# A change to a kernel

A Trainium2 kernel in raw Bass. Each change is traced through the code before it is run; then its result is given, and at the end why.

## The kernel

This version passes the check below. Parts that the changes do not touch are left out, as marked.

~~~python
import concourse.bass as bass
from concourse import mybir
from contextlib import ExitStack
class Chain:
    def __init__(self, engine, sem, base=0):
        self.engine, self.sem, self.base, self.n = engine, sem, base, 0
    def link(self, instruction):
        self.n += 1
        instruction.then_inc(self.sem, 1)
        self.engine.wait_ge(self.sem, self.base + self.n)
def reuse(engine, sem, n):
    if not (isinstance(n, int) and n == 0):
        engine.wait_ge(sem, n)
def at(k, each, offset):
    return k * each + offset
def wait_at(engine, sem, k, each, offset):
    if not isinstance(k, int) or k * each + offset > 0:
        engine.wait_ge(sem, k * each + offset)
def loop_halves(engine, first, end, turn):
    rounds = (end - first) // 2
    with engine.Fori(0, rounds) as k:
        for u in (0, 1):
            turn(k * 2 + (first + u), (first + u) % 2, k + (first + u) // 2)
    for i in range(first + 2 * rounds, end):
        turn(i, i % 2, i // 2)
def gnn_kernel(nc, x, src, dst, edge, W1, b1, g1, be1, W2, b2, g2, be2, W3, b3, eps1, out):
# ... lines 27 to 31 left out
    AX = mybir.AxisListType.X
    ds = bass.ds
    P = 128
    NODES, D = x.shape
    EDGES = edge.shape[0]
    EPS = 1e-5
    TG = 5
    EG = TG * P
    S = 5
    G = EDGES // EG
    SB = G // S
    WIN = 48
    NW = -(-NODES // WIN)
    HC = TG * D
    NP = 125
# ... lines 47 to 49 left out
    PT = S * CT
# ... lines 51 to 53 left out
    BODY = 4 * S
# ... lines 55 to 57 left out
    edge_v = edge.rearrange("(g p j) c -> g p j c", p=P, j=TG)
    src_v = src.rearrange("(sb n) -> sb n", sb=SB)
    dst_v = dst.rearrange("(sb n) -> sb n", sb=SB)
    first_v = dst.rearrange("(o g n) -> o g n", o=1, n=EG)[:, :, 0]
    x_v = x.rearrange("(p t) c -> p t c", p=NP)
    out_v = out.rearrange("(p t) c -> p (t c)", p=NP)
    h_dram = nc.dram_tensor("h_scratch", (G, D, EG), fp32, kind="Internal").ap()
    x1_dram = nc.dram_tensor("x1_scratch", (NODES, D), fp32, kind="Internal").ap()
    counts_dram = nc.dram_tensor("counts_scratch", (NODES,), fp32, kind="Internal").ap()
    shares_dram = nc.dram_tensor("shares_scratch", (NODES,), fp32, kind="Internal").ap()
    x1_v = x1_dram.rearrange("(p t) c -> p (t c)", p=NP)
    def col(v):
        return v.rearrange("(a b) -> a b", b=1)
    ctx = ExitStack()
    with ctx:
        def sb(where, name, shape, dt=fp32):
            return where.enter_context(nc.sbuf_tensor(name, shape, dt))
        in_use = []
        def sem(name):
            in_use.append(nc.alloc_semaphore(name))
            return in_use[-1]
        def sems(name):
            return [sem(f"{name}{s}") for s in range(S)]
        def clear_semaphores():
            nc.clear_and_free_semaphores(list(in_use))
            nc.all_engine_barrier()
            in_use.clear()
        steps = ctx.enter_context(nc.semaphore("steps"))
        def carry_wait(engine):
            engine.sem_inc(steps, 1)
        gathered_x = [ctx.enter_context(nc.semaphore(f"gathered_x{s}")) for s in range(2 * S)]
        gathered_x1 = [ctx.enter_context(nc.semaphore(f"gathered_x1{s}")) for s in range(2 * S)]
        gathered_general = ctx.enter_context(nc.semaphore("gathered_general"))
        table = sb(ctx, "table", [P, NODES + WIN])
        x_nodes = sb(ctx, "x_nodes", [NP, NT * D])
        src_idx = sb(ctx, "src_idx", [P, (SB + 1) * S * TG], int32)
        rel5 = sb(ctx, "rel5", [P, G, TG])
        base_all = sb(ctx, "base_all", [P, G])
        base_row = sb(ctx, "base_row", [1, SB, 8], int32)
        idx_ring = sb(ctx, "idx_ring", [P, S, TG], int32)
        ident = sb(ctx, "ident", [P, P])
        halves = sb(ctx, "halves", [P, P])
        window = sb(ctx, "window", [P, WIN])
        flag = sb(ctx, "flag", [1, 1], int32)
        W1_sb = sb(ctx, "W1_sb", [2 * D, D])
        W2_sb = sb(ctx, "W2_sb", [2 * D, D])
        W3T = sb(ctx, "W3T", [2 * D, D])
        b1c = sb(ctx, "b1c", [P, 1])
        g1c = sb(ctx, "g1c", [P, 1])
        be1c = sb(ctx, "be1c", [P, 1])
        b2c = sb(ctx, "b2c", [D, 1])
        g2c = sb(ctx, "g2c", [D, 1])
        be2c = sb(ctx, "be2c", [D, 1])
        b3c = sb(ctx, "b3c", [D, 1])
        eps_c = sb(ctx, "eps_c", [P, 1])
        scale_col = sb(ctx, "scale_col", [P, 1])
        shift_col = sb(ctx, "shift_col", [P, 1])
        scale2 = sb(ctx, "scale2", [D, 1])
        shift2 = sb(ctx, "shift2", [D, 1])
        epsP = sb(ctx, "epsP", [P, 1])
        PS = ctx.enter_context(nc.psum_tensor("PS", [P, 8, 512], fp32))
        def banks(first, n, parts, cols):
            return PS[0:parts, first:first + n, :].rearrange("p b c -> p (b c)")[:, 0:cols]
        x3 = x_nodes[:, :].rearrange("p (t c) -> p t c", c=D)
        table_t = table[:, 0:NODES].rearrange("f (p t) -> f t p", t=NT)
        idx_flat = idx_ring[:, :, :].rearrange("p s j -> p (s j)")
        window_regs = [nc.vector.alloc_register(f"window_reg{s}") for s in range(S)]
        pair_regs = [[nc.vector.alloc_register(f"window_reg_{two}_{s}") for s in range(S)] for two in range(2)]
        def pair_windows(dve, two):
            return [dve.snap(reg, min_val=0, max_val=NODES - 1) for reg in pair_regs[two]]
        def load_pair_windows(dve, i, two):
            dve.load(pair_regs[two], base_row[0:1, ds(i, 1), 0:S].rearrange("o a q -> o (a q)"))
            return pair_windows(dve, two)
        def all_bodies(engine, body):
            body(0, BODY)
            with engine.Fori(1, BODIES) as k:
                body(k, BODY)
            body(BODIES, G - BODIES * BODY)
        def load_windows(dve, i):
            dve.load(window_regs, base_row[0:1, ds(i, 1), 0:S].rearrange("o a q -> o (a q)"))
        def windows_of_turn(dve):
            return [dve.snap(reg, min_val=0, max_val=NODES - 1) for reg in window_regs]
        def index_tiles(rows):
            return rows[:, :].bitcast(fp32).rearrange("sb (q p j) -> sb q j p", q=S, j=TG)
        def turn_indices(pe, n, q, tiles, put):
            for j in range(TG):
                to = banks(2 * (n % 2), 2, P, TG * P)[:, j * P:j * P + SB]
                last = nc.tensor.transpose(to, tiles[:, q, j, :], ident[0:SB, 0:SB])
            last.then_inc(put, 1)
# ... lines 147 to 155 left out
        with ExitStack() as here:
# ... lines 157 to 162 left out
            with ExitStack() as prep:
# ... lines 164 to 173 left out
                with nc.Block() as block:
                    @block.sync
                    def _(sp):
                        sp.dma_start(src_rows[:, :], src_v).then_inc(s_src, 16)
                        sp.dma_start(dst_rows[:, :], dst_v).then_inc(s_dst, 16)
                        sp.dma_start(base_in[:, :], first_v, allow_slow_non_contiguous=True).then_inc(s_first, 16)
                        sp.dma_start(x_nodes[:, :], x_v.rearrange("p t c -> p (t c)")).then_inc(s_x, 16)
                    @block.scalar
                    def _(act):
                        for to, of in ((W3_sb[:, 0, :], W3), (W3_sb[:, 1, :], W3), (W1_sb[:, :], W1),
                                       (b1c[0:D, :], col(b1)), (b1c[D:P, :], col(b1)),
                                       (g1c[0:D, :], col(g1)), (g1c[D:P, :], col(g1)),
                                       (be1c[0:D, :], col(be1)), (be1c[D:P, :], col(be1)),
                                       (W2_sb[:, :], W2), (b2c[:, :], col(b2)), (g2c[:, :], col(g2)),
                                       (be2c[:, :], col(be2)), (b3c[:, :], col(b3)),
                                       (eps_c[:, :], eps1.partition_broadcast(P))):
                            act.dma_start(to, of).then_inc(s_w, 16)
                    @block.gpsimd
                    def _(pool):
                        nc.gpsimd.memset(ident[:, :], 0.0).then_inc(s_zero, 1)
# ... lines 194 to 204 left out
                        nc.gpsimd.tensor_copy(window[:, :], iota_i[:, :]).then_inc(s_const, 1)
                        nc.gpsimd.memset(table[:, 0:TABLE_POOL], 0.0)
                    @block.tensor
                    def _(pe):
                        pe.wait_ge(s_ident, 1)
                        for q in range(S):
                            pe.wait_ge(src_float, q + 1)
                            if q >= 2:
                                pe.wait_ge(pieces_taken, q - 1)
                            turn_indices(pe, q, q, index_tiles(src_rows), pieces_put)
                    @block.vector
                    def _(dve):
                        nc.vector.memset(table[:, TABLE_POOL:], 0.0)
                        dve.wait_ge(s_src, 16)
                        for q in range(S):
                            part = src_rows[:, q * EG:(q + 1) * EG]
                            nc.vector.tensor_copy(part.bitcast(fp32), part).then_inc(src_float, 1)
                        dve.wait_ge(s_const, 1)
                        for q in range(S):
                            dve.wait_ge(pieces_put, q + 1)
                            take_indices(q, q, src_idx[:, 0:G * TG]).then_inc(pieces_taken, 1)
                        dve.wait_ge(pieces_taken, S)
                        nc.vector.tensor_copy(idx_flat, src_idx[:, 0:S * TG])
# ... lines 228 to 231 left out
            RING = 2 * S
# ... lines 233 to 241 left out
            hot = sb(here, "hot_a", [P, 5, 2, TG, WIN], bf16)
# ... lines 243 to 252 left out
            hot_ready = sem("a_hot_ready")
            count_added = sem("count_added")
            e_loaded = [sem(f"e_loaded{r}") for r in range(RING)]
            gathered = gathered_x
# ... lines 257 to 269 left out
            with nc.Block() as block:
                @block.sync
                def _(sp):
                    def body(k, slots):
                        for s in range(slots):
                            wait_at(sp, rows_done, k, BODY, s + 1 - RING)
                            sp.dma_start(Z[:, s % RING, :, D:2 * D], edge_v[at(k, BODY, s)]).then_inc(e_loaded[s % RING], 16)
                    all_bodies(sp, body)
                    sp.wait_ge(s_x, 16)
                @block.gpsimd
                def _(pool):
                    for g in range(G):
                        r = g % RING
                        if g >= RING:
                            pool.wait_ge(rows_done, g + 1 - RING)
                            carry_wait(pool)
                        for j in range(TG):
                            n = g * TG + j
                            nc.gpsimd.indirect_dma_start(
                                out=Z[:, r, j, 0:D], out_offset=None, in_=x,
                                in_offset=bass.IndirectOffsetOnAxis(ap=src_idx[:, n:n + 1], axis=0)
                            ).then_inc(gathered[r], 16)
                @block.tensor
                def _(pe):
# ... lines 294 to 299 left out
                    for c in range(0, G, 512):
                        n = min(512, G - c)
                        last = nc.tensor.matmul(PS[:, 4 + c // 512, 0:n], ones_row[:, :],
                                                base_f[0:1, c:c + n], start=True, stop=True)
                    last.then_inc(base_put, 1)
                    pe.wait_ge(s_w, 16 * WEIGHTS)
                    nc.tensor.transpose(PS[:, 6, 0:D], W3_sb[:, :, :].rearrange("o a i -> o (a i)"),
                                        ident[0:D, 0:D]).then_inc(w3_put, 1)
# ... lines 308 to 311 left out
                    def turn_rows(k, s):
                        r = s % RING
                        wait_at(pe, zt_taken, k, BODY, s - 1)
                        pe.wait_ge(e_loaded[r], at(k, 32, 16 * (s // RING) + 16))
                        pe.wait_ge(gathered[r], at(k, 32 * TG, 16 * TG * (s // RING) + 16 * TG))
                        for j in range(TG):
                            last = nc.tensor.transpose(banks(2 * (s % 2), 2, P, EG)[:, j * P:(j + 1) * P],
                                                       Z[:, r, j, :], ident[:, :])
                        last.then_inc(rows_done, 1)
                    def dense(k, s, alone):
                        q, ab = s // 2, s % 2
                        bank = 4 + 2 * (q % 2)
                        pe.wait_ge(zt_taken, at(k, BODY, s + 1))
# ... lines 325 to 332 left out
                        pe.wait_ge(hot_ready, at(k, BODY, s + 1))
                        for j in range(TG):
                            last = nc.tensor.matmul(PS[0:D, bank + ab, HC:HC + WIN], ones_bf[:, :],
                                                    hot[:, q % 5, ab, j, :], start=(j == 0), stop=(j == TG - 1))
                        last.then_inc(dense_done, 1)
                    def body(k, slots):
                        for s in range(slots):
                            if not (slots < BODY and s == slots - 1):
                                turn_rows(k, s + 1)
                            dense(k, s, slots < BODY and s == slots - 1)
# ... lines 343 to 353 left out
                def _(act):
                    def store(k, q):
                        act.wait_ge(h_ready, at(k, 10, q + 1))
                        act.dma_start(h_dram[ds(at(k, BODY, 2 * q), 2)].rearrange("g f c -> (g f) c"),
                                      h_ring[:, q % 5, :]).then_inc(h_stored[q % 5], 16)
                    def body(k, slots):
                        for s in range(slots):
                            act.wait_ge(rows_done, at(k, BODY, s + 1))
                            wait_at(act, dense_done, k, BODY, s - 1)
                            act.activation(ZT[:, s % 2, :], banks(2 * (s % 2), 2, P, EG), ACT.Copy).then_inc(zt_taken, 1)
                            if s % 2 == 1 and not (isinstance(k, int) and k == 0 and s == 1):
                                store(k, s // 2 - 1)
# ... lines 366 to 374 left out
                def _(dve):
# ... lines 376 to 396 left out
                    nc.vector.tensor_tensor(bad[:, :], most[:, :], least[:, :], ALU.add).then_inc(bad_ready, 1)
                    for c in (0, D):
                        last = nc.vector.tensor_tensor(halves[:, c:c + D], ident[:, 0:D], ident[:, D:P], ALU.add)
# ... lines 400 to 407 left out
                    def one_hot(k, s):
                        wait_at(dve, dense_done, k, BODY, s + 1 - 10)
                        nc.vector.tensor_tensor(
                            hot[:, s // 2 % 5, s % 2, :, :], window[:, :].unsqueeze(1).to_broadcast([P, TG, WIN]),
                            rel5[:, ds(at(k, BODY, s), 1), :].rearrange("p g t -> p (g t)").unsqueeze(2)
                            .to_broadcast([P, TG, WIN]), ALU.is_equal).then_inc(hot_ready, 1)
                    def count(k, s, firsts):
                        wait_at(dve, count_added, k, BODY, s)
                        nc.vector.tensor_tensor(table[0:D, ds(firsts[s % S], WIN)], table[0:D, ds(firsts[s % S], WIN)],
                                                PS[0:D, 4 + s % 4, HC:HC + WIN], ALU.add).then_inc(count_added, 1)
                    def pair(k, q, firsts):
                        bank = 4 + 2 * (q % 2)
                        dve.wait_ge(dense_done, at(k, BODY, 2 * q + 2))
                        for c in range(2):
                            nc.vector.bn_stats(stats[:, ds(at(k, 120, 12 * q + 6 * c), 6)],
                                               PS[:, bank + c, 0:HC]).then_inc(stats_done, 1)
# ... lines 424 to 426 left out
                        nc.vector.tensor_scalar(h_ring[:, q % 5, :].rearrange("p (c e) -> p c e", c=2),
                                                PS[:, bank:bank + 2, 0:HC], b1c[:, :], None,
                                                ALU.add).then_inc(h_ready, 1)
                    def body(k, slots):
                        firsts = {}
# ... lines 432 to 438 left out
                        if slots < BODY:
# ... lines 440 to 442 left out
                            nc.vector.bn_stats(stats[:, 6 * (G - 1):6 * G], PS[:, bank, 0:HC]).then_inc(stats_done, 1)
                            count(k, 2 * q, firsts[0])
                            dve.wait_ge(h_stored[q % 5], 32 * k)
                            nc.vector.tensor_scalar(h_ring[0:D, q % 5, :].rearrange("p (c e) -> p c e", c=2),
                                                    PS[0:D, bank:bank + 2, 0:HC], b1c[0:D, :], None,
                                                    ALU.add).then_inc(h_ready, 1)
# ... lines 449 to 468 left out
        def pass_b(here):
            hT = sb(here, "hT", [P, 5, EG])
            mT = sb(here, "mT", [P, 5, EG])
            msg = sb(here, "msg", [P, 5, TG, 2, D])
            hot = sb(here, "hot", [P, 5, 2, TG, WIN])
# ... lines 474 to 478 left out
            hot_ready = sem("hot_ready")
            summed = sem("summed")
            added = sem("added")
# ... lines 482 to 485 left out
            with nc.Block() as block:
                @block.sync
                def _(sp):
                    def body(k, slots):
                        for q in range(slots // 2):
                            wait_at(sp, silu_done, k, 10, q + 1 - 5)
                            sp.dma_start(hT[:, q % 5, :], h_dram[ds(at(k, BODY, 2 * q), 2)].rearrange("g f c -> (g f) c")
                                         ).then_inc(h_loaded[q % 5], 16)
                    all_bodies(sp, body)
                    sp.wait_ge(silu_done, PAIRS + 1 - 5)
                    sp.dma_start(hT[0:D, 2, :], h_dram[G - 1]).then_inc(h_loaded[2], 16)
                @block.scalar
                def _(act):
# ... lines 499 to 508 left out
                    def body(k, slots):
                        for q in range(slots // 2):
                            silu(k, q + 1, D if slots < BODY and q + 1 == slots // 2 else P)
                            take(k, q, 2)
                        if slots < BODY:
                            take(k, slots // 2, 1)
# ... lines 515 to 517 left out
                def _(pe):
                    def turn_rows(k, q, parts):
# ... lines 520 to 522 left out
                        for j in range(TG):
                            by_act = int(j >= DVE_TILES)
                            n = j - by_act * DVE_TILES
                            last = nc.tensor.transpose(PS[:, 2 * (q % 2) + by_act, n * P:n * P + parts],
                                                       mT[0:parts, q % 5, j * P:(j + 1) * P], ident[0:parts, 0:parts])
                        last.then_inc(turned, 1)
                    def segment_sum(k, q, ab):
                        for j in range(TG):
                            last = nc.tensor.matmul(PS[D:P, 4 + 2 * (q % 2) + ab, 0:WIN], msg[:, q % 5, j, ab, :],
                                                    hot[:, q % 5, ab, j, :], start=(j == 0), stop=(j == TG - 1))
                        last.then_inc(summed, 1)
                    def body(k, slots):
# ... lines 535 to 551 left out
                def _(dve):
                    def one_hot(k, q, slots):
                        wait_at(dve, summed, k, BODY, 2 * q + 2 - 10)
                        nc.vector.tensor_tensor(
                            hot[:, q % 5, 0:slots, :, :].rearrange("p g t w -> p (g t) w"),
                            window[:, :].unsqueeze(1).to_broadcast([P, slots * TG, WIN]),
                            rel5[:, ds(at(k, BODY, 2 * q), slots), :].rearrange("p g t -> p (g t)").unsqueeze(2)
                            .to_broadcast([P, slots * TG, WIN]), ALU.is_equal).then_inc(hot_ready, 1)
# ... lines 560 to 564 left out
                    def add(k, s, firsts):
                        dve.wait_ge(summed, at(k, BODY, s + 1))
                        wait_at(dve, added, k, BODY, s)
                        first = firsts[s // S][s % S]
                        nc.vector.tensor_tensor(table[D:P, ds(first, WIN)], table[D:P, ds(first, WIN)],
                                                PS[D:P, 4 + s % 4, 0:WIN], ALU.add).then_inc(added, 1)
                    def body(k, slots):
                        firsts = {} if isinstance(k, int) and k == 0 else {-1: pair_windows(dve, 1)}
# ... lines 573 to 597 left out
        with ExitStack() as here:
            h_slot = sb(here, "h_slot", [D, EG])
            silu_slot = sb(here, "silu_slot", [D, EG])
            msg = sb(here, "msg_g", [P, TG, 2 * D])
            hot = sb(here, "hot_g", [P, TG, WIN])
# ... lines 603 to 606 left out
            msg_ready = sem("gb_msg_ready")
            hot_ready = sem("gb_hot_ready")
            summed = sem("gb_summed")
            added = sem("gb_added")
# ... lines 611 to 613 left out
            with nc.Block() as block:
                @block.sync
                def _(sp):
                    with sp.If(sp.value_load(flag[0:1, 0:1], min_val=0, max_val=1) > 0):
                        with sp.Fori(0, G) as g:
                            sp.wait_ge(silu_done, g + 1)
                            sp.dma_start(h_slot[:, :], h_dram[g]).then_inc(h_in, 16)
                @block.scalar
                def _(act):
                    with act.If(act.value_load(flag[0:1, 0:1], min_val=0, max_val=1) > 0):
                        act.sem_inc(silu_done, 1)
                        with act.Fori(0, G) as g:
                            act.wait_ge(h_in, g * 16 + 16)
                            act.wait_ge(turned, g + 1)
                            act.activation(silu_slot[:, :], h_slot[:, :], ACT.Silu, bias=shift_col[0:D, :],
                                           scale=scale_col[0:D, :]).then_inc(silu_done, 1)
                @block.tensor
                def _(pe):
                    with pe.If(pe.value_load(flag[0:1, 0:1], min_val=0, max_val=1) > 0):
                        pe.wait_ge(ones_set, 1)
                        pe.sem_inc(turned, 1)
                        pe.sem_inc(summed, 1)
                        with pe.Fori(0, G) as g:
                            pe.wait_ge(silu_done, g + 2)
                            pe.wait_ge(msg_ready, g + 1)
                            carry_wait(pe)
                            for j in range(TG):
                                last = nc.tensor.transpose(PS[:, 2, j * D:(j + 1) * D],
                                                           silu_slot[:, j * P:(j + 1) * P], ident[0:D, 0:D])
                            last.then_inc(turned, 1)
                            pe.wait_ge(msg_ready, g + 2)
                            carry_wait(pe)
                            with pe.Fori(0, NW) as w:
                                pe.wait_ge(hot_ready, g * NW + w + 1)
                                pe.wait_ge(added, g * NW + w + 1)
                                for j in range(TG):
                                    last = nc.tensor.matmul(PS[:, 1, 0:WIN], msg[:, j, :], hot[:, j, :],
                                                            start=(j == 0), stop=(j == TG - 1))
                                last.then_inc(summed, 1)
                @block.vector
                def _(dve):
                    with dve.If(dve.value_load(flag[0:1, 0:1], min_val=0, max_val=1) > 0):
                        nc.vector.memset(msg[:, :, 0:D], 1.0).then_inc(ones_set, 1)
                        dve.sem_inc(added, 1)
                        dve.sem_inc(moved_on, 1)
                        dve.sem_inc(msg_ready, 1)
                        with dve.Fori(0, G) as g:
                            chain = Chain(dve, gb_chain, g * 6)
                            dve.wait_ge(turned, g + 2)
                            nc.vector.tensor_copy(msg[:, :, D:2 * D],
                                                  PS[:, 2, 0:HC].rearrange("p (t c) -> p t c", c=D)
                                                  ).then_inc(msg_ready, 1)
# ... lines 666 to 669 left out
                            with dve.Fori(0, NW) as w:
                                dve.wait_ge(summed, g * NW + w + 1)
                                dve.wait_ge(moved_on, g * NW + w + 1)
                                nc.vector.tensor_tensor(
                                    hot[:, :, :], window[:, :].unsqueeze(1).to_broadcast([P, TG, WIN]),
                                    cur[:, 0, :].unsqueeze(2).to_broadcast([P, TG, WIN]),
                                    ALU.is_equal).then_inc(hot_ready, 1)
                                dve.wait_ge(hot_ready, g * NW + w + 1)
                                nc.vector.tensor_scalar(cur[:, 0, :], cur[:, 0, :], -float(WIN), None,
                                                        ALU.add).then_inc(moved_on, 1)
                                dve.wait_ge(summed, g * NW + w + 2)
                                dve.wait_ge(added, g * NW + w + 1)
                                nc.vector.tensor_tensor(table[:, ds(w * WIN, WIN)], table[:, ds(w * WIN, WIN)],
                                                        PS[:, 1, 0:WIN], ALU.add).then_inc(added, 1)
        wide_z = [NP, PT, D]
        def norm_sems(name):
            return {n: sem(f"{name}_{n}") for n in ("z_ready", "chain", "centered", "squared", "var_ready",
                                                    "root_done")}
        def norm_vector(dve, turned, sm, square, mean, var):
            def moment(i):
                dve.wait_ge(sm["squared"], i + 1)
                carry_wait(dve)
                nc.vector.reduce_sum(var[:, ds(i * PT, PT)], square[:, :, :], AX).then_inc(sm["var_ready"], 1)
            def turn(i):
# ... lines 694 to 696 left out
                nc.vector.tensor_tensor(z, z, banks(0, 3, NP, PT * D).rearrange("p (t c) -> p t c", c=D),
                                        ALU.add).then_inc(sm["z_ready"], 1)
# ... lines 699 to 713 left out
        def norm_act(act, sm, square, var, activations):
            def squares(i):
# ... lines 716 to 718 left out
                act.activation(square[:, :, :], x3[:, ds(i * PT, PT), :], ACT.Square).then_inc(sm["squared"], 1)
# ... lines 720 to 729 left out
        def norm_turn_back(pe, i, s, sm, act_ring, act_ready, act_turned):
# ... lines 731 to 734 left out
            for t in range(CT):
                n = s * CT + t
                last = nc.tensor.transpose(banks(0, 3, NP, PT * D)[:, n * D:(n + 1) * D],
                                           act_ring[:, s, t * NP:(t + 1) * NP], ident[0:D, 0:D])
            last.then_inc(act_turned[s], 1)
        clear_semaphores()
        with ExitStack() as here:
# ... lines 742 to 786 left out
            with nc.Block() as block:
                @block.sync
                def _(sp):
# ... lines 790 to 797 left out
                    def turn(i, half, n):
                        for s in range(S):
                            sp.wait_ge(x1_ready[s], i + 1)
                            sp.dma_start(x1_v[:, ds((i * S + s) * (CT * D), CT * D)],
                                         x1_tiles(half, s, 0, CT).rearrange("p t c -> p (t c)")
                                         ).then_inc(x1_stored[half][s], 16)
# ... lines 804 to 809 left out
                def _(pool):
                    pool.dma_start(counts_dram.rearrange("(o n) -> o n", o=1), table[0:1, 0:NODES]).then_inc(counts_out, 16)
# ... lines 812 to 826 left out
                def _(pe):
                    def turn(i):
                        for s in range(S):
# ... lines 830 to 832 left out
                            for u in range(2):
                                last = nc.tensor.transpose(PS[:, s, u * NP:(u + 1) * NP],
                                                           x_ring[:, s, 2 * u:2 * u + 2, :].rearrange("p t c -> p (t c)"),
                                                           ident[0:NP, 0:NP])
                            last.then_inc(x_turned[s], 1)
# ... lines 838 to 862 left out
                    def turn(i, half, n):
                        for s in range(S):
# ... lines 865 to 867 left out
                            for u in range(2):
                                last = nc.tensor.transpose(PS[:, s, u * NP:(u + 1) * NP],
                                                           x1_tiles(half, s, 2 * u, 2 * u + 2)
                                                           .rearrange("p t c -> p (t c)"), ident[0:NP, 0:NP])
                            last.then_inc(x1_turned[s], 1)
# ... lines 873 to 875 left out
                def _(act):
# ... lines 877 to 886 left out
                    def turn(i):
                        for s in range(S):
                            act.wait_ge(h2_put, i * S + s + 1)
                            carry_wait(act)
                            act.activation(table_t[0:D, ds((i * S + s) * CT, CT), :],
# ... lines 892 to 899 left out
                    def silu(i):
                        for s in range(S):
                            reuse(act, act_turned[s], i)
                            carry_wait(act)
                            act.activation(act_ring[:, s, :].rearrange("f (t p) -> f t p", t=CT),
                                           table_t[0:D, ds((i * S + s) * CT, CT), :], ACT.Silu,
# ... lines 906 to 918 left out
                def _(dve):
                    chain = Chain(dve, count_chain)
                    nc.vector.tensor_scalar(eps1c[:, :], eps_c[:, :], 1.0, None, ALU.add)
# ... lines 922 to 924 left out
                    for n in range(3):
                        sums = table[D:P, n * QUARTER:(n + 1) * QUARTER]
                        dve.wait_ge(shares_in[n], 16)
                        nc.vector.tensor_tensor(sums, sums, shares[D:P, n, :], ALU.mult).then_inc(means_done, 1)
                    def turn(i):
                        for s in range(S):
                            k = i * S + s
                            dve.wait_ge(h2_ready, k + 1)
                            nc.vector.bn_stats(stats[:, ds(k * 6, 6)], table_t[0:D, ds(k * CT, CT), :]
# ... lines 934 to 936 left out
                        turn(i)
                    dve.wait_ge(h2_stats, CHUNKS)
                    nc.vector.bn_aggr(moments[:, :], stats[:, :]).then_inc(var2_in, 1)
                    dve.wait_ge(root2, 1)
                    chain = Chain(dve, n_chain)
                    chain.link(nc.vector.reciprocal(root[:, :], root[:, :]))
                    chain.link(nc.vector.tensor_tensor(scale2[:, :], root[:, :], g2c[:, :], ALU.mult))
                    chain.link(nc.vector.tensor_tensor(root[:, :], moments[:, 0:1], scale2[:, :], ALU.mult))
                    nc.vector.tensor_tensor(shift2[:, :], be2c[:, :], root[:, :], ALU.subtract).then_inc(bn2_ready, 1)
                    norm_vector(dve, act_turned, norm_n, square, mean_z, var_z)
                    def turn(i, half, n):
                        for s in range(S):
                            tiles = ds((i * S + s) * CT, CT)
                            if not isinstance(i, int) or i >= 2:
                                dve.wait_ge(x1_turned[s], i - 1)
                                dve.wait_ge(x1_stored[half][s], n * 16)
                            nc.vector.tensor_tensor(x1_tiles(half, s, 0, CT), x3[:, tiles, :],
                                                    var_z[:, tiles].unsqueeze(2).to_broadcast([NP, CT, D]),
                                                    ALU.mult).then_inc(x1_ready[s], 1)
                            if s - 2 in ODD_BY_DVE:
                                dve.wait_ge(x1_turned[s - 2], i + 1)
                                nc.vector.tensor_scalar(x_rows(i, s - 2, 1), x_put(s - 2, 1), eps1c[D:P, :], None,
                                                        ALU.mult).then_inc(x1T_ready[s - 2], 1)
                    turn(0, 0, 0)
                    turn(1, 1, 0)
# ... lines 962 to 1063 stand in the diff
            X = sb(here, "X_g", [P, TG, D])
            msg = sb(here, "msg_h", [P, TG, D])
            hot = sb(here, "hot_h", [P, TG, WIN])
            cur = sb(here, "cur_h", [P, 2, TG])
            e_in = sem("gc_e_in")
            idx_in = sem("gc_idx_in")
            rows_in = gathered_general
            sum_in = sem("gc_sum_in")
            msg_ready = sem("gc_msg_ready")
            hot_ready = sem("gc_hot_ready")
            summed = sem("gc_summed")
            added = sem("gc_added")
            moved_on = sem("gc_moved_on")
            gc_chain = sem("gc_chain")
            with nc.Block() as block:
                @block.sync
                def _(sp):
                    with sp.If(sp.value_load(flag[0:1, 0:1], min_val=0, max_val=1) > 0):
                        with sp.Fori(0, G) as g:
                            sp.wait_ge(msg_ready, g + 1)
                            sp.dma_start(E[:, :, :], edge_v[g]).then_inc(e_in, 16)
                @block.gpsimd
                def _(pool):
                    with pool.If(pool.value_load(flag[0:1, 0:1], min_val=0, max_val=1) > 0):
                        with pool.Fori(0, G) as g:
                            pool.wait_ge(idx_in, g + 1)
                            carry_wait(pool)
                            for j in range(TG):
                                nc.gpsimd.indirect_dma_start(
                                    out=X[:, j, :], out_offset=None, in_=x1_dram,
                                    in_offset=bass.IndirectOffsetOnAxis(ap=idx_ring[:, 0, j:j + 1], axis=0)
                                ).then_inc(rows_in, 16)
                @block.scalar
                def _(act):
                    with act.If(act.value_load(flag[0:1, 0:1], min_val=0, max_val=1) > 0):
                        act.sem_inc(msg_ready, 1)
                        with act.Fori(0, G) as g:
                            act.wait_ge(sum_in, g + 1)
                            act.wait_ge(added, g * NW + 1)
                            act.activation(msg[:, :, :], E[:, :, :], ACT.Relu).then_inc(msg_ready, 1)
                @block.tensor
                def _(pe):
                    with pe.If(pe.value_load(flag[0:1, 0:1], min_val=0, max_val=1) > 0):
                        pe.sem_inc(summed, 1)
                        with pe.Fori(0, G) as g:
                            pe.wait_ge(msg_ready, g + 2)
                            carry_wait(pe)
                            with pe.Fori(0, NW) as w:
                                pe.wait_ge(hot_ready, g * NW + w + 1)
                                pe.wait_ge(added, g * NW + w + 1)
                                for j in range(TG):
                                    last = nc.tensor.matmul(PS[D:P, 1, 0:WIN], msg[:, j, :], hot[:, j, :],
                                                            start=(j == 0), stop=(j == TG - 1))
                                last.then_inc(summed, 1)
                @block.vector
                def _(dve):
                    with dve.If(dve.value_load(flag[0:1, 0:1], min_val=0, max_val=1) > 0):
                        dve.sem_inc(added, 1)
                        dve.sem_inc(moved_on, 1)
                        with dve.Fori(0, G) as g:
                            nc.vector.tensor_copy(idx_ring[:, 0, :], src_idx[:, ds(g * TG, TG)]).then_inc(idx_in, 1)
                            dve.wait_ge(e_in, g * 16 + 16)
                            dve.wait_ge(rows_in, g * (16 * TG) + 16 * TG)
                            nc.vector.tensor_tensor(E[:, :, :], X[:, :, :], E[:, :, :], ALU.add).then_inc(sum_in, 1)
                            chain = Chain(dve, gc_chain, g * 6)
                            dve.wait_ge(moved_on, g * NW + 1)
                            outside(dve, chain, cur, rel5[:, ds(g, 1), :].rearrange("p a t -> p (a t)"),
                                    base_all[:, ds(g, 1)], P)
                            carry_wait(dve)
                            with dve.Fori(0, NW) as w:
                                dve.wait_ge(summed, g * NW + w + 1)
                                dve.wait_ge(moved_on, g * NW + w + 1)
                                nc.vector.tensor_tensor(
                                    hot[:, :, :], window[:, :].unsqueeze(1).to_broadcast([P, TG, WIN]),
                                    cur[:, 0, :].unsqueeze(2).to_broadcast([P, TG, WIN]),
                                    ALU.is_equal).then_inc(hot_ready, 1)
                                dve.wait_ge(hot_ready, g * NW + w + 1)
                                nc.vector.tensor_scalar(cur[:, 0, :], cur[:, 0, :], -float(WIN), None,
                                                        ALU.add).then_inc(moved_on, 1)
                                dve.wait_ge(summed, g * NW + w + 2)
                                dve.wait_ge(added, g * NW + w + 1)
                                nc.vector.tensor_tensor(table[D:P, ds(w * WIN, WIN)], table[D:P, ds(w * WIN, WIN)],
                                                        PS[D:P, 1, 0:WIN], ALU.add).then_inc(added, 1)
        clear_semaphores()
        with ExitStack() as here:
# ... lines 1149 to 1158 left out
            with nc.Block() as block:
                @block.sync
                def _(sp):
                    def turn(i):
                        sp.wait_ge(y_ready, i + 1)
                        sp.dma_start(out_v[:, ds(i * (PT * D), PT * D)],
                                     x_nodes[:, ds(i * (PT * D), PT * D)]).then_inc(y_stored, 16)
                    turn(0)
                    with sp.Fori(1, PIECES) as i:
                        turn(i)
                    sp.wait_ge(y_stored, 16 * PIECES)
                @block.tensor
                def _(pe):
# ... lines 1172 to 1190 left out
                def _(act):
                    def relu(i):
                        for s in range(S):
                            act.wait_ge(lin_put[s], i + 1)
                            reuse(act, act_turned[s], i)
                            act.activation(act_ring[:, s, :], PS[0:D, 3 + s, 0:CN], ACT.Relu,
                                           bias=b3c[:, :]).then_inc(act_ready[s], 1)
                    norm_act(act, norm_o, square, var_z, relu)
                @block.vector
                def _(dve):
                    norm_vector(dve, act_turned, norm_o, square, mean_z, var_z)
                    def turn(i):
                        y = x3[:, ds(i * PT, PT), :]
                        nc.vector.tensor_tensor(y, y, var_z[:, ds(i * PT, PT)].unsqueeze(2).to_broadcast(wide_z),
                                                ALU.mult).then_inc(y_ready, 1)
                    turn(0)
                    with dve.Fori(1, PIECES) as i:
                        turn(i)
# ... lines 1209 to 1227 left out
~~~

## The check

Each version is built for the chip and then run in the instruction-level simulator with its race detector on. The run must end, and the outputs must be finite and agree with the reference within bounds. A version can fail by a data race, a semaphore race, a deadlock, NaN or inf, wrong values, a read of memory that it has not written, or a refusal by the build. The simulator fills memory that was never written with NaN and refuses most reads of bytes that still belong to an earlier tile.

## Change 1, to the kernel above

~~~diff
--- before.py
+++ after.py
@@ -962,102 +962,96 @@
                     loop_halves(dve, 2, PIECES, turn)
         clear_semaphores()
         with ExitStack() as here:
-            RING = 2 * S
-            E = sb(here, "E", [P, RING, TG, D])
-            X = sb(here, "X", [P, RING, TG, D])
-            msg = sb(here, "msg_c", [P, S, TG, D])
-            hot = sb(here, "hot_c", [P, S, TG, WIN])
-            e_loaded = [sem(f"c_e_loaded{r}") for r in range(RING)]
+            GROUP = 2 * S
+            E = sb(here, "E", [P, BODY, TG, D])
+            X = sb(here, "X", [P, BODY, TG, D])
+            hot = sb(here, "hot_c", [P, BODY, TG, WIN])
+            e_loaded = [sem(f"c_e_loaded{s}") for s in range(BODY)]
             gathered = gathered_x1
-            sum_put = sem("sum_put")
+            sum_ready = sem("sum_ready")
             hot_ready = sem("c_hot_ready")
             msg_ready = sem("c_msg_ready")
-            summed = sem("c_summed")
+            group_summed = sem("c_group_summed")
             added = sem("c_added")
             x1_kept = sem("x1_kept")
             with nc.Block() as block:
                 @block.sync
                 def _(sp):
-                    def load(k, s):
-                        wait_at(sp, sum_put, k, BODY, s + 1 - RING)
-                        sp.dma_start(E[:, s % RING, :, :], edge_v[at(k, BODY, s)]).then_inc(e_loaded[s % RING], 16)
                     def body(k, slots):
                         for s in range(slots):
-                            load(k, s)
-                            if isinstance(k, int) and k == 0 and s == RING - 1:
+                            wait_at(sp, group_summed, k, 2, s // GROUP - 1)
+                            sp.dma_start(E[:, s, :, :], edge_v[at(k, BODY, s)]).then_inc(e_loaded[s], 16)
+                            if isinstance(k, int) and k == 0 and s == GROUP - 1:
                                 sp.dma_start(x_nodes[:, :], x1_v).then_inc(x1_kept, 16)
                     all_bodies(sp, body)
                     sp.wait_ge(x1_kept, 16)
                 @block.gpsimd
                 def _(pool):
                     for g in range(G):
-                        r = g % RING
-                        if g >= RING:
-                            pool.wait_ge(sum_put, g + 1 - RING)
+                        s = g % BODY
+                        if g >= BODY:
+                            pool.wait_ge(sum_ready, g + 1 - BODY)
                             carry_wait(pool)
                         for j in range(TG):
                             n = g * TG + j
                             nc.gpsimd.indirect_dma_start(
-                                out=X[:, r, j, :], out_offset=None, in_=x1_dram,
+                                out=X[:, s, j, :], out_offset=None, in_=x1_dram,
                                 in_offset=bass.IndirectOffsetOnAxis(ap=src_idx[:, n:n + 1], axis=0)
-                            ).then_inc(gathered[r], 16)
-                @block.tensor
-                def _(pe):
-                    def edge_sum(k, s):
-                        r = s % RING
-                        wait_at(pe, msg_ready, k, BODY, s - 1)
-                        pe.wait_ge(e_loaded[r], at(k, 32, 16 * (s // RING) + 16))
-                        nc.tensor.matmul(PS[:, s % 2, 0:HC], ident[:, :], E[:, r, :, :].rearrange("p t c -> p (t c)"),
-                                         start=True, stop=False)
-                        pe.wait_ge(gathered[r], at(k, 32 * TG, 16 * TG * (s // RING) + 16 * TG))
-                        nc.tensor.matmul(PS[:, s % 2, 0:HC], ident[:, :], X[:, r, :, :].rearrange("p t c -> p (t c)"),
-                                         start=False, stop=True).then_inc(sum_put, 1)
-                    def segment_sum(k, s):
-                        pe.wait_ge(hot_ready, at(k, BODY, s + 1))
-                        pe.wait_ge(msg_ready, at(k, BODY, s + 1))
-                        wait_at(pe, added, k, BODY, s + 1 - S)
-                        for j in range(TG):
-                            last = nc.tensor.matmul(PS[D:P, 2 + s % S, 0:WIN], msg[:, s % S, j, :], hot[:, s % S, j, :],
-                                                    start=(j == 0), stop=(j == TG - 1))
-                        last.then_inc(summed, 1)
-                    def body(k, slots):
-                        for s in range(slots):
-                            if not (slots < BODY and s == slots - 1):
-                                edge_sum(k, s + 1)
-                            segment_sum(k, s)
-                    edge_sum(0, 0)
-                    all_bodies(pe, body)
+                            ).then_inc(gathered[s % GROUP], 16)
                 @block.scalar
                 def _(act):
                     def body(k, slots):
                         for s in range(slots):
-                            act.wait_ge(sum_put, at(k, BODY, s + 1))
-                            wait_at(act, summed, k, BODY, s + 1 - S)
-                            act.activation(msg[:, s % S, :, :].rearrange("p t c -> p (t c)"), PS[:, s % 2, 0:HC],
-                                           ACT.Relu).then_inc(msg_ready, 1)
+                            act.wait_ge(sum_ready, at(k, BODY, s + 1))
+                            act.activation(E[:, s, :, :], E[:, s, :, :], ACT.Relu).then_inc(msg_ready, 1)
                     all_bodies(act, body)
+                @block.tensor
+                def _(pe):
+                    def body(k, slots):
+                        for s in range(slots):
+                            if s % GROUP == 0:
+                                wait_at(pe, added, k, BODY, s - GROUP)
+                            pe.wait_ge(hot_ready, at(k, BODY, s + 1))
+                            pe.wait_ge(msg_ready, at(k, BODY, s + 1))
+                            at_col = s % GROUP * WIN
+                            for j in range(TG):
+                                last = nc.tensor.matmul(PS[D:P, s // GROUP, at_col:at_col + WIN], E[:, s, j, :],
+                                                        hot[:, s, j, :], start=(j == 0), stop=(j == TG - 1))
+                            if s % GROUP == GROUP - 1 or s == slots - 1:
+                                last.then_inc(group_summed, 1)
+                    all_bodies(pe, body)
                 @block.vector
                 def _(dve):
                     def one_hot(k, s):
-                        wait_at(dve, summed, k, BODY, s + 1 - S)
                         nc.vector.tensor_tensor(
-                            hot[:, s % S, :, :], window[:, :].unsqueeze(1).to_broadcast([P, TG, WIN]),
+                            hot[:, s, :, :], window[:, :].unsqueeze(1).to_broadcast([P, TG, WIN]),
                             rel5[:, ds(at(k, BODY, s), 1), :].rearrange("p a t -> p (a t)").unsqueeze(2)
                             .to_broadcast([P, TG, WIN]), ALU.is_equal).then_inc(hot_ready, 1)
-                    def add(k, s, first):
-                        dve.wait_ge(summed, at(k, BODY, s + 1))
-                        wait_at(dve, added, k, BODY, s)
-                        nc.vector.tensor_tensor(table[D:P, ds(first, WIN)], table[D:P, ds(first, WIN)],
-                                                PS[D:P, 2 + s % S, 0:WIN], ALU.add).then_inc(added, 1)
+                    def edge_sum(k, s):
+                        dve.wait_ge(e_loaded[s], at(k, 16, 16))
+                        dve.wait_ge(gathered[s % GROUP], at(k, 32 * TG, 16 * TG * (s // GROUP + 1)))
+                        nc.vector.tensor_tensor(E[:, s, :, :], X[:, s, :, :], E[:, s, :, :],
+                                                ALU.add).then_inc(sum_ready, 1)
+                    def add_group(k, half, slots):
+                        dve.wait_ge(group_summed, at(k, 2, half + 1))
+                        for n in range(slots):
+                            s = half * GROUP + n
+                            if n % S == 0:
+                                firsts = load_pair_windows(dve, at(k, 4, s // S), s // S % 2)
+                            wait_at(dve, added, k, BODY, s)
+                            nc.vector.tensor_tensor(table[D:P, ds(firsts[n % S], WIN)],
+                                                    table[D:P, ds(firsts[n % S], WIN)],
+                                                    PS[D:P, half, n * WIN:(n + 1) * WIN], ALU.add).then_inc(added, 1)
                     def body(k, slots):
                         for s in range(slots):
-                            if s % S == 0:
-                                load_windows(dve, at(k, 4, s // S))
-                                firsts = windows_of_turn(dve)
-                            if not (slots < BODY and s == slots - 1):
-                                one_hot(k, s + 1)
-                            add(k, s, firsts[s % S])
-                    one_hot(0, 0)
+                            one_hot(k, s)
+                            edge_sum(k, s)
+                            if s == min(GROUP, slots) - 1 and not (isinstance(k, int) and k == 0):
+                                add_group(k - 1, 1, GROUP)
+                            elif s == BODY - 1:
+                                add_group(k, 0, GROUP)
+                        if slots < BODY:
+                            add_group(k, 0, slots)
                     all_bodies(dve, body)
         with ExitStack() as here:
             E = sb(here, "E_g", [P, TG, D])
~~~

### Trace

1. Hunks in order. Buffers: E and X grow from 10 slots to 20 (`BODY`), hot from 5 to 20, and msg is removed. Semaphores: e_loaded goes from 10 to 20, `sum_put` becomes `sum_ready`, `summed` becomes `group_summed`, and `gathered = gathered_x1` stays. SP: E loads wait on `group_summed`. Pool: gathers fill X[s], wait on `sum_ready` at distance 20, and increment `gathered[s % GROUP]`. PE: the identity sums go, and ten slots share one bank, in banks 0 and 1. ACT: Relu in place on E. DVE: one_hot without a wait, `edge_sum`, and `add_group` reading banks 0 and 1 with `load_pair_windows`.

2. Sizes. S=5, so BODY=20 and GROUP=10. `halves` adds ident[:, 0:D] to ident[:, D:P], so D=64 and HC=320. How many slots has the last body? It must be odd in groups and a multiple of S (SB = G // S). Pass B loads its last single group into `hT[0:D, 2]`, and pass A waits `32 * k` for that slot, which means two earlier stores per body and q=2. That gives 5 slots. `add_group(k, 0, 5)` therefore reads columns 0 to 239, and a full group ends at 480 of 512 columns. No bank is overrun.

3. Space. Old: 12800+12800+6400+4800 = 36800 bytes per partition. New: 25600+25600+19200 = 70400. Growth is 33600 bytes. NODES is not printed, so the total cannot be formed. Pass B's printed buffers already take 48000. Nothing visible refuses the build.

4. E slots. `wait_at(sp, group_summed, k, 2, s // GROUP - 1)`: for k=1, s=0 the wait is for 1, which is group 0 to 9 of body 0 summed; s=10 waits for 2. The last body, k=B and s=0 to 4, waits 2B-1. PE is the last reader of each slot, after DVE (`sum_ready`) and ACT (`msg_ready`). Each e_loaded[s] has one load per body and the wait is `16k+16`; the next load comes only after PE has used the previous one. E is sound.

5. PE and banks. `wait_at(pe, added, k, BODY, s - GROUP)`: k=1, s=0 needs 10 adds (half 0 of body 0), and s=10 needs 20. PE increments `group_summed` at s=9 and s=19, then once at s=4 of the last body, giving 2B+1; `add_group` waits 2k+half+1, which matches. Does start=True at each slot damage earlier columns? The Trainium skill's PSUM page says first_mm clears written bits across the bank, not data, and each slot's five matmuls finish before the next slot's begin. The earlier columns keep their sums. DVE reads a bank only after its whole group, while PE is in the other bank. Matmuls complete in order, so one increment covers ten slots.

6. hot without a wait. For k=1, s=0 to 9 it overwrites body 0's first half: DVE passed `add_group(0, 0, 10)` at s=19 of body 0, which waited for group_summed 1. For s=10 to 19 it passed `add_group(0, 1, 10)` at s=9 of body 1, which waited for 2. In the last body, s=0 to 4 follow the wait at s=19 of body B-1. The earlier waits on the same queue close it.

7. Deadlock? Body 0 on DVE runs 20 hots and sums and then waits for group_summed 1; PE needs hot_ready 10 and msg_ready 10, both already supplied. Body 1 on DVE, s=0 to 9, needs E loads gated on group_summed 1, then waits for group_summed 2, and PE's second half of body 0 needs no adds (offset 0 at k=0). PE's body 1, s=0, needs 10 adds, made at the end of body 0. In the last body, min(10,5)-1=4 triggers `add_group(B-1, 1, 10)`, then `add_group(B, 0, 5)`. No cycle.

8. Windows. `load_pair_windows(dve, at(k, 4, s // S), s // S % 2)`: half 1 loads rows 4k+2 and 4k+3; the last body loads 4B = SB-1. `wait_at(dve, added, k, BODY, s)` puts consecutive overlapping table adds in order. Right rows and order.

9. X and its semaphores. Pool: `if g >= BODY: pool.wait_ge(sum_ready, g + 1 - BODY)`, and the gather ends in `.then_inc(gathered[s % GROUP], 16)`. The X bytes are free: g=20 waits for sum_ready 1, after X[0] was read. But what separates increments on one semaphore? g=0 makes five gathers into X[0] that raise gathered[0] by 80. g=10 has s=10, writes X[10], and raises the same gathered[0] by 80. For g=0 to 19 Pool waits on nothing at all.

10. DVE: `dve.wait_ge(gathered[s % GROUP], at(k, 32 * TG, 16 * TG * (s // GROUP + 1)))`, which for k=0, s=0 is gathered[0] >= 80. At that time g=10's five gathers may be in flight, and their per-engine increments count toward the same 80. Does queue order on Pool close it? The Trainium skill's DMA page says nothing orders DMAs across the 16 engines, and that two DMAs in flight sharing a semaphore let a wait pass before the earlier one has landed; it asks for one semaphore per in-flight slot. One slow engine on g=0 with a fast engine already at g=10 gives 80 with part of X[0] missing.

11. Did the removed code hold this off? Its Pool wait was `sum_put, g + 1 - RING` with RING 10, so g=10 was issued only after group 0's sum, which itself followed the wait for 80. That wait is now at distance 20 while the semaphores stay ten. A middle trip repeats it: g=30 waits for sum_ready 11, whereas group 20, sharing gathered[0], is summed only at sum_ready 21. So the wait for 240 can be met by increments of group 30. `carry_wait(pool)` only increments `steps` and orders nothing here. The fault stands in every body except where the groups run out.

12. Operands. DVE adds two SBUF tensors, both from partition 0; ACT reads and writes SBUF; PE takes E (fp32, 64 columns) and hot, with output on partitions 64 to 127. All legal.

13. Weighing. Counts, banks, hot, E and table order hold. The one fault is gathered[s % GROUP], shared by two gathers that can be in flight together, so a wait can be met by the wrong increments; a read of X before its data follows from the same cause. The forecast is that the check reports a semaphore race at the first `edge_sum` waits, with a data race on X as its possible other name.

Verdict before the run: it fails with a semaphore race (chance of passing: 5 in 100).

### Result

The version failed with a semaphore race.

~~~text
SemaphoreRace: Pool (I-16716) increments semaphore 111:gathered_x10 from 80 to 96 and is not ordered after DVE (I-27666)'s wait for it >= 80, which can be met by Pool (I-16566) (incremented it to 16), Pool (I-16569) (incremented it to 32), Pool (I-16572) (incremented it to 48), Pool (I-16575) (incremented it to 64), Pool (I-16578) (incremented it to 80) and also by Pool (I-16569) (incremented it to 32), Pool (I-16572) (incremented it to 48), Pool (I-16575) (incremented it to 64), Pool (I-16578) (incremented it to 80) and this update: on hardware the wait may pass after either.
~~~

## Trying a fix

Steps 9 to 11 found it: `gathered_x10` is `gathered[0]`; I-16566 to I-16578 are the five gathers of g=0, raising it to 80, and I-16716, taking it to 96, is the first gather of g=10. DVE I-27666 is the wait for 80 in `edge_sum`.

~~~diff
--- before.py
+++ after.py
@@ -87,5 +87,5 @@
             engine.sem_inc(steps, 1)
         gathered_x = [ctx.enter_context(nc.semaphore(f"gathered_x{s}")) for s in range(2 * S)]
-        gathered_x1 = [ctx.enter_context(nc.semaphore(f"gathered_x1{s}")) for s in range(2 * S)]
+        gathered_x1 = [ctx.enter_context(nc.semaphore(f"gathered_x1{s}")) for s in range(4 * S)]
         gathered_general = ctx.enter_context(nc.semaphore("gathered_general"))
         table = sb(ctx, "table", [P, NODES + WIN])
@@ -998,5 +998,5 @@
                                 out=X[:, s, j, :], out_offset=None, in_=x1_dram,
                                 in_offset=bass.IndirectOffsetOnAxis(ap=src_idx[:, n:n + 1], axis=0)
-                            ).then_inc(gathered[s % GROUP], 16)
+                            ).then_inc(gathered[s], 16)
                 @block.scalar
                 def _(act):
@@ -1030,5 +1030,5 @@
                     def edge_sum(k, s):
                         dve.wait_ge(e_loaded[s], at(k, 16, 16))
-                        dve.wait_ge(gathered[s % GROUP], at(k, 32 * TG, 16 * TG * (s // GROUP + 1)))
+                        dve.wait_ge(gathered[s], at(k, 16 * TG, 16 * TG))
                         nc.vector.tensor_tensor(E[:, s, :, :], X[:, s, :, :], E[:, s, :, :],
                                                 ALU.add).then_inc(sum_ready, 1)
~~~

Each X slot now owns a semaphore, raised by 80 per body. Group g+20 is issued only after `sum_ready` shows the sum of group g, which followed the wait for that slot's full count, so no foreign increment can meet it. Ten more semaphores stay allocated throughout; the total rests partly on left-out lines but likely stays below the 256 on the core, of which some are reserved. The other counts in the trace hold, so a hidden second fault is the smaller risk. Chance of passing: 88 in 100.

The patched version passed the check.

The run confirms that the three hunks together pass the check; the patched version was not run on a chip. This is a cure: group g+20 is the next user of a semaphore, and Pool issues it only after `sum_ready` reaches g+1. Both the 20-slot distance and its overlap stay; the price is ten more semaphores. The forecast's total below 256 rested partly on left-out lines.

## Why change 1 failed

A DMA wait proves a landing only if increments that it does not count are ordered after the wait, or after the increments that it counts. The gathers of group 10 were ordered after neither. The Trainium skill's DMA page gives the reason: nothing orders DMAs across the 16 engines.

Before the change, `pool.wait_ge(sum_put, g + 1 - RING)` supplied the first of these orders with the same ten semaphores.

A chip could be harmed too (not run): the DMA page reports stale data, seen in one test program, when two DMAs in flight share a semaphore.

The trace in hindsight. The forecast before the run was right, by the right cause. Steps 9 to 11 decided it, and they hold. Step 11's middle trip recounts: group 20 waits for 160 + 80 = 240, and group 30 needs only `sum_ready` 11. Step 2's five-slot last body is inferred from `h_stored` and `hT[0:D, 2]`, since the lines that define `BODIES` are left out, and step 3 leaves the space total open. The patched version keeps those buffers and the bank, hot and window code, and its pass settles these doubts for the check.

To carry over. When a ring of DMA destinations is deepened and the reuse wait moves with it, check that the completion semaphores grow too, or that another wait still orders the transfers that share one, so that no transfer in flight for a later slot can help to meet an earlier slot's wait.
